# A change to a kernel

A Trainium2 kernel in Tile for eight cores. Each change is traced through the code before it is run; then its result is given, and at the end why.

## The inputs

From the reference program:

~~~python
kernel_name = 'mk_prb_d1_jaxref_r4_1d2902'
_drawn_inputs = setup_float32
def setup_float32(seed: int=0):
    np.random.seed(seed)
    _w = jnp.asarray
    def _L0_attn_setup():
        import jax, jax.numpy as jnp
        import numpy as np
        import math
        H = 512
        NH = 16
        HD = H // NH
        THETA = 10000.0
        def rotate_half(x):
            x1, x2 = (x[..., :HD // 2], x[..., HD // 2:])
            return jnp.concatenate((-x2, x1), axis=-1)
        def rope_tables(seq_len, dtype):
            inv_freq = 1.0 / THETA ** (np.arange(0, HD, 2, dtype=np.float32) / HD)
            t = np.arange(seq_len, dtype=np.float32)
            freqs = np.einsum('i,j->ij', t, inv_freq)
            emb = np.concatenate((freqs, freqs), axis=-1)
            return (jnp.asarray(np.cos(emb), dtype), jnp.asarray(np.sin(emb), dtype))
        key = jax.random.key(0)
        ks = jax.random.split(key, 5)
        B, S = (2, 512)
        scale = 1.0 / math.sqrt(H)
        return {'hidden_states': jax.random.normal(ks[0], (B, S, H), jnp.float32), 'Wq': jax.random.normal(ks[1], (H, H), jnp.float32) * scale, 'Wk': jax.random.normal(ks[2], (H, H), jnp.float32) * scale, 'Wv': jax.random.normal(ks[3], (H, H), jnp.float32) * scale, 'Wo': jax.random.normal(ks[4], (H, H), jnp.float32) * scale}
    _L0_attn_in = _L0_attn_setup()
    def _L0_ffn_setup():
        import jax, jax.numpy as jnp
        import numpy as np
        E = 64
        K = 4
        H = 512
        I = 384
        C = 64
        B, S = (1, 512)
        key = jax.random.key(0)
        ks = jax.random.split(key, 8)
        sh = 1.0 / np.sqrt(H).astype(np.float32)
        si = 1.0 / np.sqrt(I).astype(np.float32)
        return {'x': jax.random.normal(ks[0], (B, S, H), jnp.float32), 'w_router': jax.random.normal(ks[1], (E, H), jnp.float32) * sh, 'w_gate': jax.random.normal(ks[2], (E, H, I), jnp.float32) * sh, 'w_up': jax.random.normal(ks[3], (E, H, I), jnp.float32) * sh, 'w_down': jax.random.normal(ks[4], (E, I, H), jnp.float32) * si, 'w_sh_gate': jax.random.normal(ks[5], (H, I), jnp.float32) * sh, 'w_sh_up': jax.random.normal(ks[6], (H, I), jnp.float32) * sh, 'w_sh_down': jax.random.normal(ks[7], (I, H), jnp.float32) * si}
    _L0_ffn_in = _L0_ffn_setup()
    _d = {'L0_attn_hidden_states': _L0_attn_in['hidden_states'], 'L0_attn_Wq': _L0_attn_in['Wq'], 'L0_attn_Wk': _L0_attn_in['Wk'], 'L0_attn_Wv': _L0_attn_in['Wv'], 'L0_attn_Wo': _L0_attn_in['Wo'], 'L0_ffn_w_router': _L0_ffn_in['w_router'], 'L0_ffn_w_gate': _L0_ffn_in['w_gate'], 'L0_ffn_w_up': _L0_ffn_in['w_up'], 'L0_ffn_w_down': _L0_ffn_in['w_down'], 'L0_ffn_w_sh_gate': _L0_ffn_in['w_sh_gate'], 'L0_ffn_w_sh_up': _L0_ffn_in['w_sh_up'], 'L0_ffn_w_sh_down': _L0_ffn_in['w_sh_down']}
    _x0 = _d['L0_attn_hidden_states']
    _d['L0_attn_hidden_states'] = jax.random.normal(jax.random.fold_in(jax.random.key(0), 1), (8, 512, 512), dtype=_x0.dtype)
    del _x0
    return _d
def setup_float32(seed=0):
    import zlib
    import numpy as np
    out = dict(_drawn_inputs(seed))
    spreads = {}
    factors = {}
    for name, (base, spread) in spreads.items():
        noise = np.random.default_rng([zlib.crc32(name.encode()), seed]).standard_normal(out[name].shape)
        drawn = base * np.exp(spread * noise) if base else spread * noise
        out[name] = jnp.asarray(drawn.astype(out[name].dtype))
    for name, factor in factors.items():
        out[name] = (out[name] * factor).astype(out[name].dtype)
    return out
def setup_inputs():
    return {k: jnp.asarray(v).astype(jnp.bfloat16) for k, v in setup_float32(0).items()}
~~~

## The kernel

This version passes the check below.

~~~python
from contextlib import ExitStack
import numpy as np
import ml_dtypes
import concourse.bass as bass
from concourse import mybir
from concourse.libnrt import ArmIdentity, get_dma_mask_from_physical
BF = mybir.dt.bfloat16
F32 = mybir.dt.float32
I32 = mybir.dt.int32
AF = mybir.ActivationFunctionType
OP = mybir.AluOpType
AX = mybir.AxisListType
GROUPS = [list(range(8))]
CORES = ("core_a", "core_b", "hbm")
H, S, NH, HD, E, I, C = 512, 512, 16, 32, 64, 384, 64
EPS = 1e-5
SCALE = 1.0 / float(np.sqrt(HD))
BIG = 1e6
SAFE = 60.0
def input_shard_spec():
    return {
        "L0_attn_Wq": (CORES, None),
        "L0_attn_Wk": (CORES, None),
        "L0_attn_Wv": (CORES, None),
        "L0_attn_Wo": (CORES, None),
        "L0_ffn_w_gate": (CORES, None, None),
        "L0_ffn_w_up": (CORES, None, None),
        "L0_ffn_w_down": (CORES, None, None),
    }
def _tables():
    inv = 1.0 / 10000.0 ** (np.arange(0, HD, 2, dtype=np.float32) / HD)
    fr = np.einsum("i,j->ij", np.arange(S, dtype=np.float32), inv)
    emb = np.concatenate((fr, fr), axis=-1)
    cos, sin = np.cos(emb).T, np.sin(emb).T
    t = {}
    t["ident"] = np.eye(128)
    t["cos"] = np.tile(cos, (4, 1))
    t["sin"] = np.tile(sin, (4, 1))
    rot = np.zeros((128, 128))
    for g in range(4):
        for i in range(16):
            rot[g * 32 + i, g * 32 + 16 + i] = -1.0
            rot[g * 32 + 16 + i, g * 32 + i] = 1.0
    t["rotT"] = rot.T
    t["before"] = np.triu(np.ones((128, 128)), 1)
    t["ones"] = np.ones((128, 128))
    be = np.arange(64)
    pre = ((be[:, None] % 8) == (be[None, :] % 8)) & (be[:, None] // 8 < be[None, :] // 8)
    t["pre"] = np.concatenate([pre.astype(np.float32), np.zeros((64, 64))], axis=0)
    cm = np.full((64, 8, 64), BIG)
    for p in range(64):
        cm[p, p % 8] = np.arange(64)
    t["cmat"] = np.concatenate([cm.reshape(64, 512), np.zeros((64, 512))], axis=0)
    nrm = np.zeros((128, 108))
    for p in range(128):
        nrm[p, 44 + p // 32] = 1.0
    t["nrm"] = nrm
    off, cols, arrs = {}, 0, []
    for k, v in t.items():
        off[k] = (cols, v.shape[1])
        cols += v.shape[1]
        arrs.append(v)
    tab = np.concatenate(arrs, axis=1).astype(np.float32).astype(ml_dtypes.bfloat16)
    e = np.arange(64)
    slot = (e % 8 // 2) * 1024 + (e // 8) * 128 + (e % 2) * 64 + 1
    f = np.zeros((128, 67), np.float32)
    f[:, 0:64] = slot[None, :]
    f[:, 64] = np.arange(128) % 64
    f[:, 65] = np.arange(128) % 64 + 1
    f[:, 66] = np.arange(128) // 8 * 512
    return tab, off, f
def kernel(tc, ins, outs):
    nc = tc.nc
    out = outs[0]
    V, A, G, P, SY = nc.vector, nc.scalar, nc.gpsimd, nc.tensor, nc.sync
    x_all = ins["L0_attn_hidden_states"]
    tab, off, ftab = _tables()
    dtab = nc.inline_tensor(tab, name="ctab")
    dftab = nc.inline_tensor(ftab, name="cftab")
    pid = nc.sync.partition_id()
    with tc.sbuf_pool(name="one", bufs=1) as p1, tc.sbuf_pool(name="two", bufs=2) as p2, \
            tc.sbuf_pool(name="prob", bufs=2) as pp, \
            tc.psum_pool(name="mm", bufs=4) as mm, tc.psum_pool(name="sc", bufs=2) as scp, \
            tc.tile_pool(name="dram", bufs=1, space=bass.MemoryType.DRAM) as dp, \
            ExitStack() as stack:
        stack.enter_context(tc.manual_schedule(engines={mybir.EngineType.PE, mybir.EngineType.Activation,
                                                        mybir.EngineType.DVE, mybir.EngineType.Pool}))
        def bank(dt=F32):
            return mm.tile([128, 2048 // mybir.dt.size(dt)], dt, name="bank", tag="bank")
        bulk = []
        def load(dst, src):
            d = SY.dma_start(out=dst, in_=src)
            if len(bulk) >= 3:
                tc.add_manual_dep(d.ins, bulk[-3].ins.name,
                                  mybir.DependencyInfo(mybir.DependencyClass.Sync, mybir.DependencyReason.DATA), reason="pace")
            bulk.append(d)
        warm = p1.tile([128, 1], F32, name="warm")
        V.memset(warm[:], 0.0)
        A.activation(out=warm[:], in_=warm[:], func=AF.Exp)
        ct = p1.tile([128, tab.shape[1]], BF, name="ct")
        SY.dma_start(out=ct[:, 0:128], in_=dtab[:, 0:128])
        wsh = p1.tile([128, 2, H], BF, name="wsh")
        for i, n in enumerate("qk"):
            A.dma_start(out=wsh[64 * i:64 * i + 64, 0], in_=ins[f"L0_attn_W{n}"][:, :])
        x = p1.tile([128, 4, H], BF, name="x")
        SY.dma_start(out=x[:], in_=x_all[bass.ds(pid, 1), :, :].rearrange("b (i p) h -> p (b i) h", p=128))
        wr = p1.tile([64, H], BF, name="wr")
        A.dma_start(out=wr[:], in_=ins["L0_ffn_w_router"][:, :])
        for i, n in enumerate("vo"):
            A.dma_start(out=wsh[64 * i:64 * i + 64, 1], in_=ins[f"L0_attn_W{n}"][:, :])
        def const(name, rows=128):
            o, n = off[name]
            return ct[0:rows, o:o + n]
        ident = const("ident")
        load(ct[:, 128:], dtab[:, 128:])
        ft = p1.tile([128, ftab.shape[1]], F32, name="ft")
        load(ft[:], dftab[:, :])
        we = [p1.tile([128, 4608], BF, name=f"we{e}", tag=f"we{e}") for e in range(8)]
        wg = [t[:, 0:1536].rearrange("p (k i) -> p k i", k=4) for t in we]
        wu = [t[:, 1536:3072].rearrange("p (k i) -> p k i", k=4) for t in we]
        wd = [t[:, 3072:4608].rearrange("p (k i) -> p k i", k=3) for t in we]
        wsg = p1.tile([128, 4, I], BF, name="wsg")
        wsu = p1.tile([128, 4, I], BF, name="wsu")
        wsd = p1.tile([128, 3, H], BF, name="wsd")
        def load_expert(e):
            load(wg[e], ins["L0_ffn_w_gate"][e].rearrange("(k p) i -> p k i", p=128))
            load(wu[e], ins["L0_ffn_w_up"][e].rearrange("(k p) i -> p k i", p=128))
            load(wd[e], ins["L0_ffn_w_down"][e].rearrange("(k p) i -> p k i", p=128))
        load(wsg[:], ins["L0_ffn_w_sh_gate"].rearrange("(k p) i -> p k i", p=128))
        load(wsu[:], ins["L0_ffn_w_sh_up"].rearrange("(k p) i -> p k i", p=128))
        for e in range(8):
            load_expert(e)
        load(wsd[:], ins["L0_ffn_w_sh_down"].rearrange("(k p) i -> p k i", p=128))
        def inv_sqrt(dst, var, n, key):
            v = p1.tile([128, n], F32, name=f"isv{key}")
            h = p1.tile([128, n], F32, name=f"ish{key}")
            a = p1.tile([128, n], F32, name=f"isa{key}")
            y = p1.tile([128, n], F32, name=f"isy{key}")
            V.tensor_scalar(v[:], var, EPS, None, op0=OP.add)
            V.tensor_scalar(h[:], v[:], -0.5, None, op0=OP.mult)
            V.tensor_scalar(a[:].bitcast(I32), v[:].bitcast(I32), 1, None, op0=OP.logical_shift_right)
            V.tensor_scalar(y[:].bitcast(I32), a[:].bitcast(I32), -1.0, float(0x5F3759DF), op0=OP.mult, op1=OP.add)
            for it in range(2):
                V.tensor_mul(a[:], y[:], y[:])
                V.tensor_mul(a[:], a[:], h[:])
                V.scalar_tensor_tensor(dst if it == 1 else y[:], a[:], 1.5, y[:], op0=OP.add, op1=OP.mult)
        cap = p1.tile([64, S], BF, name="cap")
        G.memset(cap[:], 128.0)
        vv = p1.tile([128, 4, NH, HD + 1], BF, name="vv")
        G.memset(vv[:, :, :, HD:HD + 1], 1.0)
        lg = p1.tile([128, 4, E + 4], F32, name="lg")
        G.memset(lg[:, :, E:E + 4], -3e38)
        yall = dp.tile([4097, H], BF, name="yall")
        zero = p1.tile([1, H], BF, name="zero")
        G.memset(zero[:], 0.0)
        SY.dma_start(out=yall[0:1, :], in_=zero[:])
        wsT = p1.tile([128, 2, 4, 128], BF, name="wsT")
        wall = p1.tile([128, 2, 8, 512], BF, name="wall")
        rw = p1.tile([64, S], BF, name="rw")
        myoff = p1.tile([64, 1], BF, name="myoff")
        col = ExitStack()
        cc1 = col.enter_context(tc.collective(replica_groups=GROUPS, shared_outs=[wall[:, 0], wall[:, 1], rw[:], myoff[:], yall[1:4097, :]], sems=8))
        waits = {}
        def share_weights(a):
            b = bank(BF)
            for k in range(4):
                P.transpose(b[:, 128 * k:128 * k + 128], wsh[:, a, 128 * k:128 * k + 128], ident)
            A.copy(out=wsT[:, a], in_=b[:, 0:512].rearrange("p (k o) -> p k o", k=4))
            waits[a] = cc1.remote_dma_broadcast_einops(wall[:, a], wsT[:, a].rearrange("p k o -> p (k o)"),
                                                       remote_sem=cc1.sems[a], repeat="R p f -> S p R f")
        def wait_weights(a):
            cc1.wait_inc(cc1.sems[a], waits[a], acquire=[wall[:, a]])
        wallv = wall[:].rearrange("p a r (k w o) -> p a r k w o", k=4, w=2)
        def wT(n, k):
            return wallv[:, 1, :, k, "vo".index(n), :]
        st = p1.tile([128, 4, 6], F32, name="st")
        mv = p1.tile([128, 4, 2], F32, name="mv")
        rstd = p1.tile([128, 4], F32, name="rstd")
        nmean = p1.tile([128, 4], F32, name="nmean")
        xT = p1.tile([128, 4, S], BF, name="xT", tag="xT")
        wrT = p1.tile([128, 4, E], BF, name="wrT")
        lg_ps = bank()
        def x_transpose(i):
            b = bank(BF)
            for k in range(4):
                P.transpose(b[:, 128 * k:128 * k + 128], x[:, i, 128 * k:128 * k + 128], ident)
            A.copy(out=xT[:, :, 128 * i:128 * i + 128], in_=b[:, 0:512].rearrange("p (k t) -> p k t", k=4))
            V.bn_stats(st[:, i], x[:, i])
            V.bn_aggr(mv[:, i], st[:, i])
        def logits(i):
            for k in range(4):
                P.matmul(lg_ps[:, E * i:E * i + E], lhsT=xT[:, k, 128 * i:128 * i + 128], rhs=wrT[:, k],
                         start=(k == 0), stop=(k == 3))
        b = bank(BF)
        for k in range(4):
            P.transpose(b[:, 64 * k:64 * k + 64], wr[:, 128 * k:128 * k + 128], ct[0:64, 0:64])
        A.copy(out=wrT[:], in_=b[:, 0:256].rearrange("p (k e) -> p k e", k=4))
        share_weights(0)
        x_transpose(0)
        x_transpose(1)
        logits(0)
        share_weights(1)
        x_transpose(2)
        logits(1)
        x_transpose(3)
        logits(2)
        ws_ps = bank()
        for k in range(4):
            P.matmul(ws_ps[:, 0:E], lhsT=const("ones"), rhs=wrT[:, k], start=(k == 0), stop=(k == 3))
        wsum = p1.tile([128, E], F32, name="wsum")
        A.copy(out=wsum[:], in_=ws_ps[:, 0:E])
        logits(3)
        inv_sqrt(rstd[:], mv[:, :, 1], 4, "x")
        V.tensor_scalar(nmean[:], mv[:, :, 0], -1.0, None, op0=OP.mult)
        nmr = p1.tile([128, 4], F32, name="nmr")
        V.tensor_mul(nmr[:], nmean[:], rstd[:])
        xn = p1.tile([128, 4, H], BF, name="xn", tag="xn")
        xnT = p1.tile([128, 4, S], BF, name="xnT", tag="xnT")
        for i in range(4):
            if i < 2:
                V.tensor_scalar(xn[:, i], x[:, i], mv[:, i, 0:1], rstd[:, i:i + 1], op0=OP.subtract, op1=OP.mult)
            else:
                A.activation(out=xn[:, i], in_=x[:, i], func=AF.Identity, scale=rstd[:, i:i + 1], bias=nmr[:, i:i + 1])
        for i in (0, 2, 1, 3):
            b = bank(BF)
            for k in range(4):
                P.transpose(b[:, 128 * k:128 * k + 128], xn[:, i, 128 * k:128 * k + 128], ident)
            A.copy(out=xnT[:, :, 128 * i:128 * i + 128], in_=b[:, 0:512].rearrange("p (k t) -> p k t", k=4))
        mx = p1.tile([128, 4, 8], F32, name="mx")
        for i in range(4):
            V.scalar_tensor_tensor(lg[:, i, 0:E], wsum[:], nmean[:, i:i + 1], lg_ps[:, E * i:E * i + E], op0=OP.mult, op1=OP.add)
        for i in range(4):
            V.max(mx[:, i], lg[:, i, 0:E])
        nb = p1.tile([128, 4], F32, name="nb")
        V.scalar_tensor_tensor(nb[:], mx[:, :, 0], -1.0, rstd[:], op0=OP.mult, op1=OP.mult)
        ex = p1.tile([128, 4, E], F32, name="ex")
        for i in range(4):
            A.activation(out=ex[:, i], in_=lg[:, i, 0:E], func=AF.Exp, scale=rstd[:, i:i + 1], bias=nb[:, i:i + 1])
        V.memset(mx[:, :, 4:8], -3e38)
        mr = p1.tile([128, 4, E + 4], F32, name="mr", tag="mr")
        for i in range(4):
            V.match_replace(mr[:, i], in_to_replace=mx[:, i], in_values=lg[:, i], imm_value=3e38)
        M = p1.tile([128, 4, E], BF, name="M")
        V.tensor_scalar(M[:], mr[:, :, 0:E], 1e38, None, op0=OP.is_ge)
        V.tensor_mul(ex[:], ex[:], M[:])
        ssum = p1.tile([128, 4], F32, name="ssum")
        V.tensor_reduce(ssum[:], ex[:], axis=AX.X, op=OP.add)
        V.reciprocal(ssum[:], ssum[:])
        Wt = p1.tile([128, 4, E], BF, name="Wt")
        V.tensor_mul(ex[:], ex[:], ssum[:].unsqueeze(2).to_broadcast([128, 4, E]))
        V.scalar_tensor_tensor(Wt[:], ex[:], 1e-30, M[:], op0=OP.max, op1=OP.mult)
        wtT = p1.tile([64, S], BF, name="wtT")
        def send_choices():
            b = bank(BF)
            for i in range(4):
                P.transpose(b[0:64, 128 * i:128 * i + 128], Wt[:, i], ident)
            A.copy(out=wtT[:], in_=b[0:64, 0:512])
            inc = cc1.remote_dma_broadcast_einops(rw[:], wtT[:], remote_sem=cc1.sems[2], rearrange="R (S e) t -> S (R e) t")
            wait_weights(1)
            cc1.wait_inc(cc1.sems[2], inc, acquire=[rw[:]])
        wait_weights(0)
        qk = p1.tile([128, 4, 2, S], BF, name="qk", tag="qk")
        raws = {}
        flag = p1.tile([1, 1], I32, name="flag")
        scl = p1.tile([128, 1], F32, name="scl")
        norms = scp.tile([128, 2, 512], F32, name="norms", tag="sp")
        def qk_project(g, w):
            b = bank()
            for k in range(4):
                for c in range(2):
                    P.matmul(b[64 * c:64 * c + 64, :], lhsT=wallv[:, 0, 2 * g + c, k, w, :], rhs=xnT[:, k],
                             start=(k == 0), stop=(k == 3), tile_position=(0, 64 * c))
            raw = p2.tile([128, S], BF, name="raw")
            A.copy(out=raw[:], in_=b[:])
            sq = p2.tile([128, S], BF, name="sq")
            A.activation(out=sq[:], in_=b[:], func=AF.Square)
            t1 = p2.tile([128, S], BF, name="t1")
            G.tensor_mul(t1[:], raw[:], const("cos"))
            raws[g, w] = raw, t1, sq
        def qk_rotate(g, w):
            raw, t1, sq = raws.pop((g, w))
            b2 = bank()
            P.matmul(b2[:], lhsT=const("rotT"), rhs=raw[:], start=True, stop=True)
            o = 44 - 32 * w - 4 * g
            P.matmul(norms[0:64, 0, :], lhsT=const("nrm")[:, o:o + 64], rhs=sq[:], start=(g == 0 and w == 0), stop=(g == 3 and w == 1))
            t2 = p2.tile([128, S], BF, name="t2")
            V.tensor_mul(t2[:], b2[:], const("sin"))
            V.tensor_add(qk[:, g, w], t1[:], t2[:])
        def v_project(j):
            b = bank()
            for k in range(4):
                P.matmul(b[:], lhsT=xnT[:, k, 128 * j:128 * j + 128], rhs=wT("v", k), start=(k == 0), stop=(k == 3))
            A.copy(out=vv[:, j, :, 0:HD], in_=b[:].rearrange("p (h d) -> p h d", h=NH))
        rm = p1.tile([64, S], BF, name="rm")
        cum = p1.tile([64, S], BF, name="cum")
        offs = p1.tile([64, 2], F32, name="offs")
        oh1 = p1.tile([64, 512], BF, name="oh1")
        oh = p1.tile([64, 512], BF, name="oh")
        aux = p1.tile([64, 2], BF, name="aux")
        offb = p1.tile([64, 1], BF, name="offb")
        axs = p1.tile([128, 4, 2], F32, name="axs")
        xe = p1.tile([128, 4, H], BF, name="xe", tag="xe")
        xeT = p1.tile([128, 4, 512], BF, name="xeT")
        thr = p1.tile([128, 4, 2], F32, name="thr")
        tidx = p1.tile([128, 4], I32, name="tidx")
        cnt = p1.tile([128, 4], F32, name="cnt")
        wslot = p1.tile([128, 4], F32, name="wslot")
        est = p1.tile([128, 4, 6], F32, name="est")
        emv = p1.tile([128, 4, 2], F32, name="emv")
        erstd = p1.tile([128, 4], F32, name="erstd")
        enmr = p1.tile([128, 4], F32, name="enmr")
        cs = p1.tile([128, 4, S], BF, name="cs", tag="xT")
        def slots_a():
            V.tensor_scalar(rm[:], rw[:], 0.0, None, op0=OP.is_gt)
            V.tensor_tensor_scan(cum[:], rm[:], cap[:], 0.0, op0=OP.add, op1=OP.min)
        def slots_o():
            of_ps = bank()
            P.matmul(of_ps[0:64, 0:1], lhsT=const("pre", 64)[:, 0:64], rhs=cum[:, S - 1:S], start=True, stop=True)
            V.tensor_scalar(offs[:, 0:1], of_ps[0:64, 0:1], 128.0, None, op0=OP.min)
            V.tensor_add(offs[:, 1:2], offs[:, 0:1], cum[:, S - 1:S])
            V.tensor_scalar(oh1[:], const("cmat", 64), offs[:, 0:1], None, op0=OP.is_ge)
            V.scalar_tensor_tensor(oh[:], const("cmat", 64), offs[:, 1:2], oh1[:], op0=OP.is_lt, op1=OP.mult)
            V.tensor_copy(aux[:, 0:1], offs[:, 0:1])
            V.tensor_copy(aux[:, 1:2], ft[0:64, 66:67])
            V.tensor_copy(offb[:], offs[:, 0:1])
        def slots_x():
            ax_ps = bank()
            for s in range(4):
                P.matmul(ax_ps[:, 2 * s:2 * s + 2], lhsT=oh[:, 128 * s:128 * s + 128], rhs=aux[:], start=True, stop=True)
            V.tensor_copy(axs[:], ax_ps[:, 0:8].rearrange("p (s a) -> p s a", s=4))
            V.tensor_scalar(thr[:, :, 0], axs[:, :, 0], -1.0, ft[:, 64:65], op0=OP.mult, op1=OP.add)
            V.tensor_scalar(thr[:, :, 1], axs[:, :, 0], 1.0, ft[:, 64:65], op0=OP.mult, op1=OP.subtract)
        def slots_b(s):
            cps = bank()
            P.matmul(cps[:], lhsT=oh[:, 128 * s:128 * s + 128], rhs=cum[:], start=True, stop=True)
            junk = p2.tile([128, S], BF, name="junk")
            V.tensor_scalar(junk[:], cps[:], thr[:, s, 0:1], 0.0, op0=OP.is_le, op1=OP.add, accum_out=cnt[:, s:s + 1])
            A.activation(out=cs[:, s], in_=cps[:], func=AF.Identity, bias=thr[:, s, 1:2])
            V.tensor_add(tidx[:, s:s + 1], cnt[:, s:s + 1], axs[:, s, 1:2])
            G.indirect_dma_start(out=xe[:, s], out_offset=None, in_=x_all.rearrange("b s h -> (b s) h"),
                                 in_offset=bass.IndirectOffsetOnAxis(ap=tidx[:, s:s + 1], axis=0))
        def slots_w(s):
            wps = bank()
            P.matmul(wps[:], lhsT=oh[:, 128 * s:128 * s + 128], rhs=rw[:], start=True, stop=True)
            junk = p2.tile([128, S], BF, name="junk2")
            V.scalar_tensor_tensor(junk[:], cs[:, s], 1.0, wps[:], op0=OP.is_equal, op1=OP.mult,
                                   accum_out=wslot[:, s:s + 1])
        def send_offsets():
            inc = cc1.remote_dma_broadcast_einops(myoff[:], offb[:], remote_sem=cc1.sems[3], rearrange="R (S e) t -> S (R e) t")
            cc1.wait_inc(cc1.sems[3], inc, acquire=[myoff[:]])
        def slots_n():
            for s in range(4):
                V.bn_stats(est[:, s], xe[:, s])
                V.bn_aggr(emv[:, s], est[:, s])
            inv_sqrt(erstd[:], emv[:, :, 1], 4, "e")
            V.scalar_tensor_tensor(enmr[:], emv[:, :, 0], -1.0, erstd[:], op0=OP.mult, op1=OP.mult)
        def slots_e():
            for s in range(4):
                if s % 2:
                    V.tensor_scalar(xe[:, s], xe[:, s], emv[:, s, 0:1], erstd[:, s:s + 1], op0=OP.subtract, op1=OP.mult)
                else:
                    A.activation(out=xe[:, s], in_=xe[:, s], func=AF.Identity, scale=erstd[:, s:s + 1], bias=enmr[:, s:s + 1])
        def slots_t(s):
            b = bank(BF)
            for k in range(4):
                P.transpose(b[:, 128 * k:128 * k + 128], xe[:, s, 128 * k:128 * k + 128], ident)
            dst, srcv = xeT[:, :, 128 * s:128 * s + 128], b[:, 0:512].rearrange("p (k c) -> p k c", k=4)
            if s % 2:
                V.tensor_copy(dst, srcv)
            else:
                A.copy(out=dst, in_=srcv)
        ao = p1.tile([128, 4, H], BF, name="ao")
        rl = p1.tile([128, 8, 4, 2], F32, name="rl")
        probs = {}
        def scores(hp, part):
            r0 = 64 * (hp % 2)
            sp = scp.tile([128, 2, 512], F32, name="sp")
            o = 0
            diag = []
            for j in ((0,), (1,), (2, 3))[part]:
                n = S - 128 * j
                for hh in range(2):
                    r = r0 + 32 * hh
                    P.matmul(sp[:, hh, o:o + n], lhsT=qk[r:r + 32, hp // 2, 1, 128 * j:128 * j + 128],
                             rhs=qk[r:r + 32, hp // 2, 0, 128 * j:], start=True, stop=True, tile_position=(r, 0))
                diag.append(o)
                o += n
            pr = pp.tile([128, 2, o], BF, name=f"pr{part}", tag=f"pr{part}", bufs=2)
            A.activation(out=pr[:], in_=sp[:, :, 0:o], func=AF.Exp, scale=scl[:, 0:1])
            for d in diag:
                G.affine_select(out=pr[:, :, d:d + 128], in_=pr[:, :, d:d + 128], pattern=[[0, 2], [1, 128]], compare_op=OP.is_ge,
                                fill=0.0, base=0, channel_multiplier=-1)
            probs[hp, part] = pr
        def weigh(hp):
            pv = bank()
            pv4 = pv[:, 0:4 * 2 * 33].rearrange("p (i h d) -> p i h d", i=4, h=2)
            pr = [probs.pop((hp, part)) for part in range(3)]
            where = [(pr[0], 0), (pr[1], 0), (pr[2], 0), (pr[2], 256)]
            for i in range(4):
                for hh in range(2):
                    for j in range(i + 1):
                        t, o = where[j]
                        o += 128 * (i - j)
                        P.matmul(pv4[:, i, hh, :], lhsT=t[:, hh, o:o + 128],
                                 rhs=vv[:, j, 2 * hp + hh, :], start=(j == 0), stop=(j == i))
            V.reciprocal(rl[:, hp], pv4[:, :, :, HD])
            V.tensor_mul(ao[:, :, 64 * hp:64 * hp + 64].rearrange("p i (h d) -> p i h d", h=2), pv4[:, :, :, 0:HD],
                         rl[:, hp].unsqueeze(3).to_broadcast([128, 4, 2, HD]))
        def check_norms():
            top = p1.tile([64, 4], F32, name="top")
            okb = p1.tile([16, 128], BF, name="okb")
            V.tensor_reduce(top[:, 0:1], norms[0:64, 0, :], axis=AX.X, op=OP.max)
            V.tensor_copy(top[0:16, 1:2], top[32:48, 0:1])
            V.tensor_mul(top[0:16, 2:3], top[0:16, 0:1], top[0:16, 1:2])
            V.tensor_scalar(top[0:16, 3:4], top[0:16, 2:3], (SAFE / SCALE) ** 2, None, op0=OP.is_le)
            V.tensor_copy(okb[:], top[0:16, 3:4].to_broadcast([16, 128]))
            b = bank()
            P.matmul(b[:, 0:1], lhsT=okb[:], rhs=const("ones")[0:16, 0:1], start=True, stop=True)
            V.tensor_scalar(scl[:], b[:, 0:1], 15.5, SCALE, op0=OP.is_ge, op1=OP.mult)
            V.tensor_copy(flag[:], b[0:1, 0:1])
        def attend_safely():
            ok = nc.values_load(flag[0:1, 0:1],
                                min_val=0, max_val=16)
            with tc.If(ok != 16):
                with tc.For_i(0, NH // 4, 1) as it:
                  for hh in range(4):
                    r, hp = 32 * hh, bass.ds(it, 1)
                    qc = p1.tile([32, 512], F32, name="fqc", tag="tgs")[:].bitcast(BF).rearrange("p (w t) -> p w t", w=2)
                    V.tensor_copy(qc.unsqueeze(1), qk[r:r + 32, hp, :, :])
                    vh = p2.tile([128, 512], BF, name="fvh", tag="t2")[:, 0:132].rearrange("p (j d) -> p j d", j=4)
                    V.tensor_copy(vh.unsqueeze(2), vv[:, :, bass.ds(4 * it + hh, 1), :])
                    for i in range(4):
                        n = 128 * i + 128
                        ps = bank()
                        P.matmul(ps[:, 0:n], lhsT=qc[:, 0, 128 * i:128 * i + 128], rhs=qc[:, 1, 0:n],
                                 start=True, stop=True)
                        sc = p1.tile([128, S], F32, name="fsc", tag="ths")
                        if i:
                            V.tensor_copy(sc[:, 0:n - 128], ps[:, 0:n - 128])
                        V.scalar_tensor_tensor(sc[:, n - 128:n], const("before"), -1e30, ps[:, n - 128:n], op0=OP.mult, op1=OP.add)
                        top = p1.tile([128, 2], F32, name="ftop")
                        V.tensor_reduce(top[:, 0:1], sc[:, 0:n], axis=AX.X, op=OP.max)
                        V.tensor_scalar(top[:, 1:2], top[:, 0:1], -SCALE, None, op0=OP.mult)
                        pb = p2.tile([128, S], BF, name="fpb", tag="raw")
                        A.activation(out=pb[:, 0:n], in_=sc[:, 0:n], func=AF.Exp, scale=SCALE, bias=top[:, 1:2])
                        bt = bank(BF)
                        for j in range(i + 1):
                            P.transpose(bt[:, 128 * j:128 * j + 128], pb[:, 128 * j:128 * j + 128], ident)
                        pT = p2.tile([128, S], BF, name="fpT", tag="t1")
                        A.copy(out=pT[:, 0:n], in_=bt[:, 0:n])
                        pv = bank()
                        for j in range(i + 1):
                            P.matmul(pv[:, 0:HD + 1], lhsT=pT[:, 128 * j:128 * j + 128], rhs=vh[:, j, :],
                                     start=(j == 0), stop=(j == i))
                        rr = p1.tile([128, 1], F32, name="frr")
                        V.reciprocal(rr[:], pv[:, HD:HD + 1])
                        V.tensor_scalar(ao[:, i, bass.ds(128 * it + 32 * hh, 32)], pv[:, 0:HD], rr[:], None, op0=OP.mult)
        def glu(dst, gp, up, n, pool, key):
            th = pool.tile([128, n], F32, name=f"th{key}")
            A.activation(out=th[:], in_=gp, func=AF.Tanh, scale=0.5)
            t = pool.tile([128, n], F32, name=f"tg{key}")
            V.scalar_tensor_tensor(t[:], th[:], 1.0, gp, op0=OP.add, op1=OP.mult)
            V.scalar_tensor_tensor(dst, t[:], 0.5, up, op0=OP.mult, op1=OP.mult)
        hs = {}
        def expert_in(e):
            gu = bank()
            for w, base in ((wg[e], 0), (wu[e], 192)):
                for mi in range(3):
                    for k in range(4):
                        P.matmul(gu[:, base + 64 * mi:base + 64 * mi + 64], lhsT=w[:, k, 128 * mi:128 * mi + 128],
                                 rhs=xeT[:, k, 64 * e:64 * e + 64], start=(k == 0), stop=(k == 3))
            hT = p2.tile([128, 192], BF, name=f"hT{e % 2}")
            glu(hT[:], gu[:, 0:192], gu[:, 192:384], 192, p2, "e")
            hs[e] = hT
        def expert_out(s):
            yp = bank()
            for mi in range(3):
                for e2 in range(2):
                    P.matmul(yp[64 * e2:64 * e2 + 64, :], lhsT=hs[2 * s + e2][:, 64 * mi:64 * mi + 64], rhs=wd[2 * s + e2][:, mi],
                             start=(mi == 0), stop=(mi == 2), tile_position=(0, 64 * e2))
            ys = p2.tile([128, H], BF, name="ys")
            V.tensor_scalar(ys[:], yp[:], wslot[:, s:s + 1], None, op0=OP.mult)
            y = yall[1 + 1024 * s:1025 + 1024 * s, :].rearrange("(r p) h -> r p h", r=8)
            ybc[s] = cc1.remote_dma_broadcast_einops(y, ys[:], remote_sem=cc1.sems[4 + s], repeat="R p f -> S R p f")
        ybc = {}
        def wait_experts():
            for s in range(4):
                cc1.wait_inc(cc1.sems[4 + s], ybc[s], acquire=[yall[1 + 1024 * s:1025 + 1024 * s, :]])
            col.close()
        hsT = p1.tile([128, 3, S], BF, name="hsT")
        def shared(mi):
            bg, bu = bank(), bank()
            for w, bb in ((wsg, bg), (wsu, bu)):
                for k in range(4):
                    P.matmul(bb[:], lhsT=w[:, k, 128 * mi:128 * mi + 128], rhs=xnT[:, k], start=(k == 0), stop=(k == 3))
            glu(hsT[:, mi], bg[:], bu[:], S, p1, "s")
        sidx = p1.tile([128, 4, 4], I32, name="sidx")
        def places():
            offrow = p1.tile([64, 128], BF, name="offrow")
            V.tensor_copy(offrow[:], myoff[:].to_broadcast([64, 128]))
            pos = bank()
            for i in range(4):
                o = pos[:, 64 * i:64 * i + 64]
                P.matmul(o, lhsT=offrow[:], rhs=ct[0:64, 0:64], start=True, stop=False)
                for i2 in range(i):
                    P.matmul(o, lhsT=const("ones"), rhs=M[:, i2], start=False, stop=False)
                P.matmul(o, lhsT=const("before"), rhs=M[:, i], start=False, stop=True)
            sl = p1.tile([128, 4, E], F32, name="sl")
            ok = p1.tile([128, 4, E], F32, name="ok", tag="mr")
            posv = pos[:, 0:256].rearrange("p (i e) -> p i e", i=4)
            V.scalar_tensor_tensor(ok[:], posv, float(C), M[:], op0=OP.is_lt, op1=OP.mult)
            V.tensor_add(sl[:], posv, ft[:, 0:64].unsqueeze(1).to_broadcast([128, 4, E]))
            V.tensor_mul(sl[:], sl[:], ok[:])
            s8 = p1.tile([128, 4, 8], F32, name="s8")
            for i in range(4):
                V.max(s8[:, i], sl[:, i])
            V.tensor_copy(sidx[:], s8[:, :, 0:4])
        qp, qr, vp = qk_project, qk_rotate, v_project
        order = [(qp, 0, 0), (qp, 0, 1), (qr, 0, 0), (send_choices,), (qp, 1, 0), (qr, 0, 1), (qp, 1, 1), (qr, 1, 0),
                 (slots_a,), (qp, 2, 0), (vp, 0), (slots_o,), (qr, 1, 1), (qp, 2, 1), (slots_x,), (vp, 1),
                 (slots_b, 0), (slots_b, 1), (qr, 2, 0), (slots_b, 2), (slots_b, 3), (qp, 3, 0), (qr, 2, 1), (qp, 3, 1), (qr, 3, 0),
                 (vp, 2), (qr, 3, 1), (vp, 3), (check_norms,), (send_offsets,),
                 (scores, 0, 0), (scores, 0, 1), (slots_n,), (shared, 0), (scores, 0, 2), (scores, 1, 0), (scores, 1, 1), (weigh, 0),
                 (slots_e,), (shared, 1), (scores, 1, 2), (slots_t, 0), (slots_t, 1), (slots_t, 2), (slots_t, 3),
                 (expert_in, 0), (scores, 2, 0), (expert_in, 1), (scores, 2, 1), (weigh, 1), (slots_w, 0), (slots_w, 1),
                 (scores, 2, 2), (expert_out, 0),
                 (expert_in, 2), (scores, 3, 0), (expert_in, 3), (scores, 3, 1), (weigh, 2), (slots_w, 2), (slots_w, 3),
                 (scores, 3, 2), (expert_out, 1),
                 (expert_in, 4), (scores, 4, 0), (expert_in, 5), (scores, 4, 1), (weigh, 3), (scores, 4, 2), (expert_out, 2),
                 (expert_in, 6), (scores, 5, 0), (expert_in, 7), (scores, 5, 1), (weigh, 4), (scores, 5, 2), (expert_out, 3),
                 (scores, 6, 0), (scores, 6, 1), (weigh, 5), (shared, 2), (scores, 6, 2),
                 (scores, 7, 0), (scores, 7, 1), (weigh, 6), (places,), (scores, 7, 2), (wait_experts,), (weigh, 7),
                 (attend_safely,)]
        for step in order:
            step[0](*step[1:])
        home = {a.logical: a.pa for a in (ArmIdentity(k, n=128) for k in range(128))}
        late = p1.tile([128, 8, H], BF, name="late", tag="qk")
        res, aoT = late[:, 0:4], late[:, 4:8]
        ev = [p1.tile([128, 8, H], BF, name=f"ev{i}", tag=f"we{i}") for i in range(4)]
        gt = [p1.tile([128, 4, H], BF, name=f"gt{i}", tag=("xe", "xT", "xn", "xnT")[i]) for i in range(4)]
        outp = []
        def gather(i):
            for k in range(4):
                G.indirect_dma_start(out=gt[i][:, k], out_offset=None, in_=yall[:, :],
                                     in_offset=bass.IndirectOffsetOnAxis(ap=sidx[:, i, k:k + 1], axis=0))
        def project_out(i):
            b = bank()
            for k in range(4):
                P.matmul(b[:], lhsT=aoT[:, k, 128 * i:128 * i + 128], rhs=wT("o", k), start=(k == 0), stop=False)
            for k in range(3):
                P.matmul(b[:], lhsT=hsT[:, k, 128 * i:128 * i + 128], rhs=wsd[:, k], start=False, stop=False)
            outp.append(b)
        def combine(i):
            for k in range(4):
                P.matmul(outp[i][:], lhsT=ident, rhs=gt[i][:, k], start=False, stop=(k == 3))
            V.tensor_add(res[:, i], outp[i][:], x[:, i])
        def assemble(cc, i):
            for arm in tc.SwitchCoreId([mybir.EngineType.Pool, mybir.EngineType.SP], n=128):
                r = arm.logical % 8
                chip = [home[arm.logical - r + c] for c in range(8)]
                if r:
                    cc.remote_dma(ev[i][:, r], res[:, i], remote_sem=cc.sems[i], pid=chip[0].pnc, routing_id=chip[0].rid,
                                  dma_engine_mask=get_dma_mask_from_physical(chip[r].phys, chip[0].phys))
                else:
                    if i == 0:
                        cc.wait_entry_barrier(synchronizes=[])
                    inc = sum(bin(get_dma_mask_from_physical(c.phys, chip[0].phys)).count("1") for c in chip[1:])
                    cc.wait_inc(cc.sems[i], inc, acquire=[ev[i][:]])
                    SY.dma_start(out=out[0:1, 128 * i:128 * i + 128, :].rearrange("b p h -> (b p) h"), in_=res[:, i])
                    SY.dma_start(out=out[1:8, 128 * i:128 * i + 128, :].rearrange("b p h -> p b h"), in_=ev[i][:, 1:8])
        for i in range(4):
            b = bank(BF)
            for k in range(4):
                P.transpose(b[:, 128 * k:128 * k + 128], ao[:, i, 128 * k:128 * k + 128], ident)
            A.copy(out=aoT[:, :, 128 * i:128 * i + 128], in_=b[:, 0:512].rearrange("p (k t) -> p k t", k=4))
        for i in range(4):
            project_out(i)
        for i in range(4):
            gather(i)
        with tc.collective(replica_groups=GROUPS, shared_outs=[t[:] for t in ev], sems=4) as cc:
            for i in range(4):
                combine(i)
                assemble(cc, i)
~~~

## The check

Each version is built for the chip and then run in the instruction-level simulator with its race detector on. The run must end, and the outputs must be finite and agree with the reference within bounds. A version can fail by a data race, a semaphore race, a deadlock, NaN or inf, wrong values, a read of memory that it has not written, or a refusal by the build. The simulator fills memory that was never written with NaN and refuses most reads of bytes that still belong to an earlier tile. Tile gives a tile its slot at its first write; tiles of one tag take their slots in the order in which the code first writes them, while other ready work may be reordered; a deadlock over slots is found when the kernel is built.

## Change 1, to the kernel above

~~~diff
--- before.py
+++ after.py
@@ -137,12 +137,17 @@
             a = p1.tile([128, n], F32, name=f"isa{key}")
             y = p1.tile([128, n], F32, name=f"isy{key}")
             V.tensor_scalar(v[:], var, EPS, None, op0=OP.add)
+            yield
             V.tensor_scalar(h[:], v[:], -0.5, None, op0=OP.mult)
             V.tensor_scalar(a[:].bitcast(I32), v[:].bitcast(I32), 1, None, op0=OP.logical_shift_right)
+            yield
             V.tensor_scalar(y[:].bitcast(I32), a[:].bitcast(I32), -1.0, float(0x5F3759DF), op0=OP.mult, op1=OP.add)
             for it in range(2):
+                yield
                 V.tensor_mul(a[:], y[:], y[:])
+                yield
                 V.tensor_mul(a[:], a[:], h[:])
+                yield
                 V.scalar_tensor_tensor(dst if it == 1 else y[:], a[:], 1.5, y[:], op0=OP.add, op1=OP.mult)
         cap = p1.tile([64, S], BF, name="cap")
         G.memset(cap[:], 128.0)
@@ -210,7 +215,8 @@
         wsum = p1.tile([128, E], F32, name="wsum")
         A.copy(out=wsum[:], in_=ws_ps[:, 0:E])
         logits(3)
-        inv_sqrt(rstd[:], mv[:, :, 1], 4, "x")
+        for _ in inv_sqrt(rstd[:], mv[:, :, 1], 4, "x"):
+            pass
         V.tensor_scalar(nmean[:], mv[:, :, 0], -1.0, None, op0=OP.mult)
         nmr = p1.tile([128, 4], F32, name="nmr")
         V.tensor_mul(nmr[:], nmean[:], rstd[:])
@@ -350,10 +356,18 @@
             cc1.wait_inc(cc1.sems[3], inc, acquire=[myoff[:]])
         def slots_n():
             for s in range(4):
+                yield
                 V.bn_stats(est[:, s], xe[:, s])
+                yield
                 V.bn_aggr(emv[:, s], est[:, s])
-            inv_sqrt(erstd[:], emv[:, :, 1], 4, "e")
+        def slots_r():
+            yield from inv_sqrt(erstd[:], emv[:, :, 1], 4, "e")
+            yield
             V.scalar_tensor_tensor(enmr[:], emv[:, :, 0], -1.0, erstd[:], op0=OP.mult, op1=OP.mult)
+        def in_turn(*steps):
+            left = [f() for f in steps]
+            while left:
+                left = [g for g in left if next(g, "end") != "end"]
         def slots_e():
             for s in range(4):
                 if s % 2:
@@ -372,6 +386,8 @@
         ao = p1.tile([128, 4, H], BF, name="ao")
         rl = p1.tile([128, 8, 4, 2], F32, name="rl")
         probs = {}
+        mask = p1.tile([128, 128], BF, name="mask")
+        V.tensor_add(mask[:], const("before"), ident)
         def scores(hp, part):
             r0 = 64 * (hp % 2)
             sp = scp.tile([128, 2, 512], F32, name="sp")
@@ -387,6 +403,10 @@
                 o += n
             pr = pp.tile([128, 2, o], BF, name=f"pr{part}", tag=f"pr{part}", bufs=2)
             A.activation(out=pr[:], in_=sp[:, :, 0:o], func=AF.Exp, scale=scl[:, 0:1])
+            if hp > 4:
+                d = pr[:, :, 0:128 * (o // 128)].rearrange("p h (c t) -> p h c t", t=128)[:, :, 0:diag[-1] // 128 + 1:2]
+                V.tensor_mul(d, d, mask[:].unsqueeze(1).unsqueeze(1).to_broadcast([128, 2, len(diag), 128]))
+                diag = []
             for d in diag:
                 G.affine_select(out=pr[:, :, d:d + 128], in_=pr[:, :, d:d + 128], pattern=[[0, 2], [1, 128]], compare_op=OP.is_ge,
                                 fill=0.0, base=0, channel_multiplier=-1)
@@ -410,12 +430,18 @@
             top = p1.tile([64, 4], F32, name="top")
             okb = p1.tile([16, 128], BF, name="okb")
             V.tensor_reduce(top[:, 0:1], norms[0:64, 0, :], axis=AX.X, op=OP.max)
+            yield
             V.tensor_copy(top[0:16, 1:2], top[32:48, 0:1])
+            yield
             V.tensor_mul(top[0:16, 2:3], top[0:16, 0:1], top[0:16, 1:2])
+            yield
             V.tensor_scalar(top[0:16, 3:4], top[0:16, 2:3], (SAFE / SCALE) ** 2, None, op0=OP.is_le)
+            yield
             V.tensor_copy(okb[:], top[0:16, 3:4].to_broadcast([16, 128]))
             b = bank()
             P.matmul(b[:, 0:1], lhsT=okb[:], rhs=const("ones")[0:16, 0:1], start=True, stop=True)
+            yield
+            yield
             V.tensor_scalar(scl[:], b[:, 0:1], 15.5, SCALE, op0=OP.is_ge, op1=OP.mult)
             V.tensor_copy(flag[:], b[0:1, 0:1])
         def attend_safely():
@@ -488,12 +514,17 @@
                 cc1.wait_inc(cc1.sems[4 + s], ybc[s], acquire=[yall[1 + 1024 * s:1025 + 1024 * s, :]])
             col.close()
         hsT = p1.tile([128, 3, S], BF, name="hsT")
-        def shared(mi):
-            bg, bu = bank(), bank()
-            for w, bb in ((wsg, bg), (wsu, bu)):
+        sh = []
+        def shared(mi, part=None):
+            if part != 2:
+                w = wsu if part == 1 else wsg
+                sh.append(bank())
                 for k in range(4):
-                    P.matmul(bb[:], lhsT=w[:, k, 128 * mi:128 * mi + 128], rhs=xnT[:, k], start=(k == 0), stop=(k == 3))
-            glu(hsT[:, mi], bg[:], bu[:], S, p1, "s")
+                    P.matmul(sh[-1][:], lhsT=w[:, k, 128 * mi:128 * mi + 128], rhs=xnT[:, k], start=(k == 0), stop=(k == 3))
+            if part is None:
+                shared(mi, 1)
+            if part in (None, 2):
+                glu(hsT[:, mi], sh[-2][:], sh[-1][:], S, p1, "s")
         sidx = p1.tile([128, 4, 4], I32, name="sidx")
         def places():
             offrow = p1.tile([64, 128], BF, name="offrow")
@@ -515,46 +546,45 @@
             for i in range(4):
                 V.max(s8[:, i], sl[:, i])
             V.tensor_copy(sidx[:], s8[:, :, 0:4])
-        qp, qr, vp = qk_project, qk_rotate, v_project
-        order = [(qp, 0, 0), (qp, 0, 1), (qr, 0, 0), (send_choices,), (qp, 1, 0), (qr, 0, 1), (qp, 1, 1), (qr, 1, 0),
-                 (slots_a,), (qp, 2, 0), (vp, 0), (slots_o,), (qr, 1, 1), (qp, 2, 1), (slots_x,), (vp, 1),
-                 (slots_b, 0), (slots_b, 1), (qr, 2, 0), (slots_b, 2), (slots_b, 3), (qp, 3, 0), (qr, 2, 1), (qp, 3, 1), (qr, 3, 0),
-                 (vp, 2), (qr, 3, 1), (vp, 3), (check_norms,), (send_offsets,),
-                 (scores, 0, 0), (scores, 0, 1), (slots_n,), (shared, 0), (scores, 0, 2), (scores, 1, 0), (scores, 1, 1), (weigh, 0),
-                 (slots_e,), (shared, 1), (scores, 1, 2), (slots_t, 0), (slots_t, 1), (slots_t, 2), (slots_t, 3),
-                 (expert_in, 0), (scores, 2, 0), (expert_in, 1), (scores, 2, 1), (weigh, 1), (slots_w, 0), (slots_w, 1),
-                 (scores, 2, 2), (expert_out, 0),
-                 (expert_in, 2), (scores, 3, 0), (expert_in, 3), (scores, 3, 1), (weigh, 2), (slots_w, 2), (slots_w, 3),
-                 (scores, 3, 2), (expert_out, 1),
-                 (expert_in, 4), (scores, 4, 0), (expert_in, 5), (scores, 4, 1), (weigh, 3), (scores, 4, 2), (expert_out, 2),
-                 (expert_in, 6), (scores, 5, 0), (expert_in, 7), (scores, 5, 1), (weigh, 4), (scores, 5, 2), (expert_out, 3),
-                 (scores, 6, 0), (scores, 6, 1), (weigh, 5), (shared, 2), (scores, 6, 2),
-                 (scores, 7, 0), (scores, 7, 1), (weigh, 6), (places,), (scores, 7, 2), (wait_experts,), (weigh, 7),
-                 (attend_safely,)]
-        for step in order:
-            step[0](*step[1:])
         home = {a.logical: a.pa for a in (ArmIdentity(k, n=128) for k in range(128))}
-        late = p1.tile([128, 8, H], BF, name="late", tag="qk")
-        res, aoT = late[:, 0:4], late[:, 4:8]
         ev = [p1.tile([128, 8, H], BF, name=f"ev{i}", tag=f"we{i}") for i in range(4)]
         gt = [p1.tile([128, 4, H], BF, name=f"gt{i}", tag=("xe", "xT", "xn", "xnT")[i]) for i in range(4)]
         outp = []
+        kept = {}
         def gather(i):
             for k in range(4):
                 G.indirect_dma_start(out=gt[i][:, k], out_offset=None, in_=yall[:, :],
                                      in_offset=bass.IndirectOffsetOnAxis(ap=sidx[:, i, k:k + 1], axis=0))
-        def project_out(i):
+        def shared_out(i):
             b = bank()
-            for k in range(4):
-                P.matmul(b[:], lhsT=aoT[:, k, 128 * i:128 * i + 128], rhs=wT("o", k), start=(k == 0), stop=False)
             for k in range(3):
-                P.matmul(b[:], lhsT=hsT[:, k, 128 * i:128 * i + 128], rhs=wsd[:, k], start=False, stop=False)
+                P.matmul(b[:], lhsT=hsT[:, k, 128 * i:128 * i + 128], rhs=wsd[:, k], start=(k == 0), stop=False)
             outp.append(b)
         def combine(i):
             for k in range(4):
-                P.matmul(outp[i][:], lhsT=ident, rhs=gt[i][:, k], start=False, stop=(k == 3))
+                P.matmul(outp[i][:], lhsT=ident, rhs=gt[i][:, k], start=False, stop=False)
+        def turn_attention():
+            late = p1.tile([128, 8, H], BF, name="late", tag="qk")
+            res, aoT = late[:, 0:4], late[:, 4:8]
+            kept.update(res=res, aoT=aoT)
+            for a in range(2):
+                b = scp.tile([128, 2, 1024], BF, name="aop", tag="sp")
+                for c in range(2):
+                    i = 2 * a + c
+                    for k in range(4):
+                        P.transpose(b[:, c, 128 * k:128 * k + 128], ao[:, i, 128 * k:128 * k + 128], ident)
+                    dst, srcv = aoT[:, :, 128 * i:128 * i + 128], b[:, c, 0:512].rearrange("p (k t) -> p k t", k=4)
+                    if c:
+                        V.tensor_copy(dst, srcv)
+                    else:
+                        A.copy(out=dst, in_=srcv)
+        def project_out(i):
+            res, aoT = kept["res"], kept["aoT"]
+            for k in range(4):
+                P.matmul(outp[i][:], lhsT=aoT[:, k, 128 * i:128 * i + 128], rhs=wT("o", k), start=False, stop=(k == 3))
             V.tensor_add(res[:, i], outp[i][:], x[:, i])
         def assemble(cc, i):
+            res = kept["res"]
             for arm in tc.SwitchCoreId([mybir.EngineType.Pool, mybir.EngineType.SP], n=128):
                 r = arm.logical % 8
                 chip = [home[arm.logical - r + c] for c in range(8)]
@@ -568,16 +598,31 @@
                     cc.wait_inc(cc.sems[i], inc, acquire=[ev[i][:]])
                     SY.dma_start(out=out[0:1, 128 * i:128 * i + 128, :].rearrange("b p h -> (b p) h"), in_=res[:, i])
                     SY.dma_start(out=out[1:8, 128 * i:128 * i + 128, :].rearrange("b p h -> p b h"), in_=ev[i][:, 1:8])
-        for i in range(4):
-            b = bank(BF)
-            for k in range(4):
-                P.transpose(b[:, 128 * k:128 * k + 128], ao[:, i, 128 * k:128 * k + 128], ident)
-            A.copy(out=aoT[:, :, 128 * i:128 * i + 128], in_=b[:, 0:512].rearrange("p (k t) -> p k t", k=4))
-        for i in range(4):
-            project_out(i)
-        for i in range(4):
-            gather(i)
+        qp, qr, vp = qk_project, qk_rotate, v_project
+        order = [(qp, 0, 0), (qp, 0, 1), (qr, 0, 0), (send_choices,), (qp, 1, 0), (qr, 0, 1), (qp, 1, 1), (qr, 1, 0),
+                 (slots_a,), (qp, 2, 0), (vp, 0), (slots_o,), (qr, 1, 1), (qp, 2, 1), (slots_x,), (vp, 1),
+                 (slots_b, 0), (slots_b, 1), (qr, 2, 0), (slots_b, 2), (slots_b, 3), (qp, 3, 0), (qr, 2, 1), (qp, 3, 1), (qr, 3, 0),
+                 (vp, 2), (qr, 3, 1), (vp, 3), (shared, 0, 0), (in_turn, check_norms, slots_n), (shared, 0, 1),
+                 (send_offsets,), (scores, 0, 0), (scores, 0, 1), (in_turn, slots_r), (slots_e,), (shared, 0, 2), (scores, 0, 2),
+                 (slots_t, 0), (slots_t, 1), (slots_t, 2), (slots_t, 3),
+                 (scores, 1, 0), (scores, 1, 1), (expert_in, 0), (weigh, 0), (expert_in, 1), (scores, 1, 2), (slots_w, 0), (slots_w, 1),
+                 (expert_in, 2), (scores, 2, 0), (expert_out, 0), (expert_in, 3), (scores, 2, 1), (weigh, 1), (slots_w, 2), (slots_w, 3),
+                 (scores, 2, 2), (expert_in, 4), (scores, 3, 0), (expert_out, 1), (expert_in, 5), (scores, 3, 1), (weigh, 2),
+                 (scores, 3, 2), (expert_in, 6), (scores, 4, 0), (expert_out, 2), (expert_in, 7), (scores, 4, 1), (weigh, 3),
+                 (scores, 4, 2), (places,), (expert_out, 3),
+                 (scores, 5, 0), (scores, 5, 1), (weigh, 4), (shared, 1), (scores, 5, 2), (wait_experts,), (gather, 0), (gather, 1),
+                 (scores, 6, 0), (scores, 6, 1), (weigh, 5), (shared, 2), (scores, 6, 2), (shared_out, 0), (gather, 2),
+                 (scores, 7, 0), (scores, 7, 1), (weigh, 6), (shared_out, 1), (scores, 7, 2), (shared_out, 2), (weigh, 7), (combine, 0),
+                 (attend_safely,), (turn_attention,), (project_out, 0), (shared_out, 3), (combine, 1), (project_out, 1)]
+        for step in order:
+            step[0](*step[1:])
         with tc.collective(replica_groups=GROUPS, shared_outs=[t[:] for t in ev], sems=4) as cc:
-            for i in range(4):
-                combine(i)
-                assemble(cc, i)
+            assemble(cc, 0)
+            gather(3)
+            assemble(cc, 1)
+            combine(2)
+            project_out(2)
+            assemble(cc, 2)
+            combine(3)
+            project_out(3)
+            assemble(cc, 3)
~~~

### Trace

1. Hunks in order.
 - `inv_sqrt` becomes a generator, and its "x" call is drained by a `for`.
 - `slots_n` is split. `slots_r` carries the root of `erstd` and `enmr`, and `in_turn` interleaves generators.
 - A new `mask` [128,128] BF is added, and `scores` for hp 5, 6, 7 masks on DVE instead of Pool.
 - `check_norms` becomes a generator.
 - `shared` can be split in three parts through the list `sh`.
 - The output is re-cut. `shared_out` opens `outp[i]` (tag "bank"), `combine` continues it, and `project_out` closes it and writes `res`.
 - `turn_attention` uses tag "sp" for its transposes and "qk" for `late`.
 - `order` is rewritten. `places`, `wait_experts` and three gathers move forward. Only the assembles, `gather(3)` and items 2 and 3 stay inside the second collective.

2. Generators. Is any tail left unrun? `left = [g for g in left if next(g, "end") != "end"]` keeps a generator while it yields None and drops it only when it finishes. Code after the last `yield` runs during that final `next`. So the second-iteration write of `dst`, the writes of `scl` and `flag`, and the `enmr` write behind `yield from` are all issued. The "x" loop drains likewise before `nmr` reads `rstd`.

3. `in_turn(check_norms, slots_n)`. Round 1 issues the reduce and no statistics. Round 2 issues the copy of `top[32:48]` and `bn_stats` for s=0. A late round issues `scl`. DVE may stall on the gather of `xe[:, 0]`. That gather needs only `tidx`, which `slots_b` issued earlier on DVE, so no cycle forms. `slots_r` follows `scores(0,1)` and precedes `slots_e`, which reads `erstd` and `enmr`. The four `slots_t` come after `slots_e`, and `expert_in(0)` after those.

4. The mask's values. The affine select keeps t - p >= 0. `before` is `np.triu(ones, 1)`, and with `ident` it gives 1 exactly where t >= p. Could inf times 0 arise? When the norms pass, scaled scores are bounded by 60, so exp stays near 1e26, finite in bf16. When they fail, `scl` is 0 and exp gives 1. No NaN comes from the product.

5. The mask's shapes. Part 0: o=512, `diag=[0]`, c=4, slice 0:1:2 gives one block. Part 1: o=384, c=3, one block. Part 2: widths 256 and 128, `diag=[0,256]`, slice 0:3:2 gives blocks 0 and 2, at columns 0 and 256. The broadcast is [128,2,len,128]. That is three free dimensions, the form `weigh` already uses with `rl` broadcast to [128,4,2,32]. Operands are SBUF bf16, all start at partition 0, and input and output name identical elements. `mask` is written before `order` runs, from `ct`, whose loads are issued earlier. It adds 256 bytes per partition.

6. PSUM capacity: "bank" has 4 slots of 2 KiB, and "sp" 2 slots of 4 KiB, making 8 banks. `aop` is 2 x 1024 x 2 = 4096 bytes, so it fits "sp". Its c=0 half goes to ACT and its c=1 half to DVE, and these lie in different banks.

7. Can the bank slots lock? Early: `sh[0]`, the bank of `check_norms` and `sh[1]` make three, and `glu` in `(shared, 0, 2)` frees two. Late: `shared_out(0)` takes A, `weigh(6)` B, `shared_out(1)` C, `shared_out(2)` D. `weigh(7)` needs a fifth tile, and B is released by the reciprocal and multiply of `weigh(6)`, both issued earlier. In `attend_safely` A, C and D stay open, so one slot serves all. `ps` is read by the copy and the `scalar_tensor_tensor` before `bt`; `bt` is read by `A.copy` before `pv`; `pv` is read by the `ao` write before the next `ps`. At most one is live at once, so the chain moves. `shared_out(3)` then finds that slot, or A after `project_out(0)`.

8. Do the open groups survive? `shared_out` starts with `start=(k == 0)`, and `combine` and `project_out` use `start=False`. The Trainium skill's PSUM page says a starting matmul clears bits over its own 2 KiB bank only. Each `outp[i]` owns a whole bank while live, so matmuls in the other slot, loop included, leave its bits alone. The sum closes with `stop=(k == 3)` before the add of `x`.

9. Other pools. `pr` has 2 buffers per tag: `scores(2,0)` comes after `weigh(0)` and `scores(2,2)` after `weigh(1)`, and later heads repeat this. `hT0` holds experts 0 and 2. Expert 4 comes after `expert_out(0)`, and expert 6 after `expert_out(1)`. `hT1` follows suit. `wslot` column s is written before `expert_out(s)`: 0 and 1 before the first, 2 and 3 before the second.

10. Gathers. `gt[0]` reuses `xe`, last read in `slots_t`. `gt[1]` reuses "xT" after `cs`, last read in `slots_w(3)`. `gt[2]` reuses `xn`, read early. `gt[3]` reuses `xnT`, last read by `shared(2)`, and is gathered after it. `sidx` comes from `places`, placed before `expert_out(3)`. `myoff` was acquired by `send_offsets`, long before. All three early gathers follow `wait_experts`, whose `wait_inc` calls acquire all of `yall[1:4097]`; row 0 is a local write.

11. Does the earlier `wait_experts` hang? It follows `expert_out(3)`, the last broadcast, on every core. Should its waits block Pool, heads 5 to 7 no longer need Pool, and head 4's selects come before. Peers need nothing sent after that point. `col.close()` comes after the last use of `rw` and `myoff`. `wall` is still read by `wT("o")` afterwards, and nothing printed writes it again.

12. Ending. `late` takes "qk" at its first write in `turn_attention`, after `attend_safely`, the last reader of `qk`. `project_out(0)` and `(1)` fill `res[:, 0]` and `res[:, 1]` before their assembles, and 2 and 3 inside the collective precede theirs. `gather(3)` queues on Pool behind `assemble(cc, 0)`. If core 0 waits there, its peers' sends of item 0 need no later work of core 0. `ev` reuses `we0` to `we3`, last read by `expert_out(1)`. `gather(2)` may be in flight when the safe loop is entered; how the back edge treats it is not printed, though its completion is a Tile dependency of `combine(2)`.

13. No failing line is found. The riskiest new access is the safe path allocating from a single free bank while three groups are open; it closes because each of `ps`, `bt` and `pv` has its last reader before the next first write. The forecast is a pass, with slot handling in the conditional loop as the remaining doubt.

Verdict before the run: it passes the check (chance of passing: 82 in 100).

### Result

The version deadlocked.

~~~text
concourse.bass_interp.DeadlockException: Deadlock detected!
Tile bank_1519 (needed by I-1502, BassTileConditionalBlock from kernel.py::450) is waiting for a slot of tag 'bank' (without tag= or offset=, a tile's tag is its name) of pool 'mm' (bufs=4); only 3 of that tag's slots are held (by bank_1394, bank_1445, bank_1457), but this control-flow block can't start until as many are free as its body uses.
If the tiles on a line above must be live at the same time, raise bufs= for their tag or give some of them another tag.
Core 0, ins I-1881, InstMatmult from kernel.py::575 deadlocked waiting for instruction I-1627, InstTensorScalarPtr from kernel.py::483 to complete in instruction I-1881
Core 0, ins I-1881, InstMatmult from kernel.py::575 deadlocked waiting for instruction I-1536, InstTensorScalarPtr from kernel.py::483 to complete in instruction I-1881
Core 0, ins I-1881, InstMatmult from kernel.py::575 deadlocked waiting for instruction I-1502, BassTileConditionalBlock from kernel.py::450 to start in instruction I-1881
Core 0, ins I-1882, InstMatmult from kernels/tile_
~~~

## Trying a fix

The message says that the conditional block I-1502, line 450, needs as many free 'bank' slots as its body uses, while bank_1394, bank_1445 and bank_1457 hold three of four. These are likely the tiles of `shared_out` 0, 1 and 2, which the new `order` opens before `attend_safely`. Only `project_out`, after it, ends them, and it needs `ao`, which the block writes. Step 13 counts one live tile in the body and accepts one free slot, but the block reserves its body's whole use before it starts. The loop's `ps`, `bt` and `pv` therefore need slots that no open group holds. Tag "sp" has two, free once the `Exp` of `scores(7,2)` has run, and `turn_attention` needs them only later. More bank slots would exceed the eight PSUM banks; moving `shared_out` would undo the change.

~~~diff
--- before.py
+++ after.py
@@ -458,5 +458,5 @@
                     for i in range(4):
                         n = 128 * i + 128
-                        ps = bank()
+                        ps = scp.tile([128, 512], F32, name="fps", tag="sp")
                         P.matmul(ps[:, 0:n], lhsT=qc[:, 0, 128 * i:128 * i + 128], rhs=qc[:, 1, 0:n],
                                  start=True, stop=True)
@@ -470,10 +470,10 @@
                         pb = p2.tile([128, S], BF, name="fpb", tag="raw")
                         A.activation(out=pb[:, 0:n], in_=sc[:, 0:n], func=AF.Exp, scale=SCALE, bias=top[:, 1:2])
-                        bt = bank(BF)
+                        bt = scp.tile([128, 1024], BF, name="fbt", tag="sp")
                         for j in range(i + 1):
                             P.transpose(bt[:, 128 * j:128 * j + 128], pb[:, 128 * j:128 * j + 128], ident)
                         pT = p2.tile([128, S], BF, name="fpT", tag="t1")
                         A.copy(out=pT[:, 0:n], in_=bt[:, 0:n])
-                        pv = bank()
+                        pv = scp.tile([128, 512], F32, name="fpv", tag="sp")
                         for j in range(i + 1):
                             P.matmul(pv[:, 0:HD + 1], lhsT=pT[:, 128 * j:128 * j + 128], rhs=vh[:, j, :],
~~~

The block no longer asks for a bank slot, and both "sp" slots are released by earlier `Exp` calls. Its three tiles are 2 KiB each, inside the 4 KiB slots, so PSUM stays at eight banks and each tile has its last reader before the next needs its slot. `shared_out(3)` still finds the fourth bank. The doubt left is a second fault behind the deadlock: `gather(2)` in flight across the block, or the order of the second collective. Chance of passing: 80 in 100.

The patched version passed the check.

The run confirms that the build no longer deadlocks and that the check passes; the patched version was not run on a chip. The patch cures the fault and keeps all the early groups. The loop gives up the use of up to four bank slots for two "sp" slots. Opening `shared_out` 0 to 2 after `attend_safely` would be another place to mend, at the cost of that part of the change and not of the whole change, as the try has it. No run tested the three lines singly.

## Why change 1 failed

The deciding rule comes from the message: this control-flow block can't start until as many 'bank' slots are free as its body uses. One free slot was refused, so the body counts for at least two; the exact count is not printed. In the kernel before the change, `project_out` opened its banks after the block, so none was held across it.

On a chip. The build stops while the instructions are being ordered, so no program exists and nothing reaches a chip.

The trace in hindsight. Step 7 looked at the right place and closed it wrongly: "A, C and D stay open, so one slot serves all." It counted which of `ps`, `bt` and `pv` are live together by data flow, and not what must be free before the block starts. Step 13 named this as the riskiest new access, then rested the pass on the same argument.

The printed code shows three `bank()` calls inside `with tc.If(ok != 16):` and three open `outp` banks that only `project_out`, fed from `ao` through `aoT`, can close. That was enough to question the entry condition.

Step 11 considered `wait_inc` blocking Pool, and step 12 a core waiting there. By default it executes nothing; later accesses to the `acquire=` buffers wait.

To carry over. When a change leaves tiles that the body does not use live across a Tile control-flow block, add, for each tag, the slots that they hold at entry to those that the body uses. If the sum exceeds `bufs`, check whether the slots held by tiles that the body does not use can be released before the block starts; a release of these that must come after the block, here because it depends on the block's own output, is a deadlock.
